# A change to a kernel

A Trainium2 kernel in raw Bass. Each change is traced through the code before it is run; then its result is given, and at the end why.

## The inputs

From the reference program:

~~~python
kernel_name = 'mk_xattn_ffn_d1_seqx_r2_1de055'
~~~

The reference program's inputs, by name, type and shape:

~~~text
x: float32 [2, 1024, 2048]
pos_BxS: int32 [2, 1024]
ctx_1024: float32 [2, 2048, 512]
L0_xattn_attn_read_w: float32 [512, 3, 4]
L0_xattn_attn_read_g: float32 [1536]
L0_xattn_attn_read_b: float32 [1536]
L0_xattn_qkv_w: float32 [3, 512, 512]
L0_xattn_attn_wod_w: float32 [520, 512]
L0_xattn_attn_wab_w: float32 [112, 512]
L0_xattn_attn_wab_b: float32 [112]
L0_xattn_attn_du_w: float32 [512, 8]
L0_xattn_attn_du_b: float32 [512]
L0_xattn_mlp_read_w: float32 [512, 2, 4]
L0_xattn_mlp_read_g: float32 [1024]
L0_xattn_mlp_read_b: float32 [1024]
L0_xattn_mlp_wod_w: float32 [520, 2048]
L0_xattn_mlp_wab_w: float32 [112, 2048]
L0_xattn_mlp_wab_b: float32 [112]
L0_xattn_mlp_du_w: float32 [512, 8]
L0_xattn_mlp_du_b: float32 [512]
L0_ffn_weight_q: int32 [2048, 2048]
L0_ffn_scale: float32 [2048, 32]
L0_ffn_zp: float32 [2048, 32]
L0_ffn_bias: float32 [2048]
~~~

## The kernel

This version passes the check below. Parts that the changes do not touch are left out, as marked.

~~~python
import math
from contextlib import ExitStack
import numpy as np
import concourse.bass as bass
from concourse import mybir
F32 = mybir.dt.float32
F32R = mybir.dt.float32r
I32 = mybir.dt.int32
BF16 = mybir.dt.bfloat16
ALU = mybir.AluOpType
ACT = mybir.ActivationFunctionType
AX = mybir.AxisListType.X
ds = bass.ds
P = 128
B, L, D = 2, 1024, 2048
T = B * L
H, C = 512, 4
# ... lines 18 to 27 left out
TILES = T // P
KD, KH, KM = D // P, H // P, M // P
# ... lines 30 to 43 left out
    def at(self, per=1, extra=0):
# ... lines 45 to 47 left out
    def turn(self, ring, per, extra=0):
# ... lines 49 to 51 left out
def steps(eng, tiles, depth, unroll, body, peel=0, start=0, after=None):
    head = -(-max(depth, peel) // unroll) * unroll
    turns = (tiles - head) // unroll
    for s in range(start, head):
        body(Step(None, s, tiles), s % unroll, lambda d, s=s: 0 <= s - d < tiles)
    if turns:
        with eng.Fori(0, turns) as i:
            base = i * unroll
            for j in range(unroll):
                body(Step(base, head + j, tiles), j, lambda d: True)
    for s in range(head + turns * unroll, tiles + depth):
        body(Step(None, s, tiles), s % unroll, lambda d, s=s: 0 <= s - d < tiles)
        if after is not None and s >= tiles:
            after(s - tiles)
# ... lines 66 to 146 left out
def build_qkv(nc, io, k):
    HD2 = HD // 2
    with ExitStack() as ctx:
# ... lines 150 to 166 left out
        with ExitStack() as c:
# ... lines 168 to 184 left out
            with nc.Block() as block:
# ... lines 186 to 202 left out
                def _(dve):
# ... lines 204 to 233 left out
                    for which, shift in ((0, 0.0), (1, 0.25)):
                        chain(dve.tensor_scalar(turn[:], ang[:], 1 / two_pi, shift, ALU.mult, ALU.add))
                        chain(dve.tensor_scalar(turn[:], turn[:], magic, None, ALU.add))
# ... lines 237 to 239 left out
                        chain(dve.scalar_tensor_tensor(red[:], turn[:], -c1, ang[:], ALU.mult, ALU.add))
                        chain(dve.scalar_tensor_tensor(red[:], turn[:], -c2, red[:], ALU.mult, ALU.add))
                        chain(dve.scalar_tensor_tensor(red[:], turn[:], -c3, red[:], ALU.mult, ALU.add))
                        if which:
                            chain(dve.tensor_scalar(red[:], red[:], math.pi / 2, None, ALU.add))
# ... lines 245 to 323 left out
        with nc.Block() as block:
            @block.sync
            def _(sp):
# ... lines 327 to 349 left out
                steps(sp, TILES, 4, 2, body)
# ... lines 351 to 353 left out
            def _(pool):
                def body(s, p, live):
                    if live(2):
# ... lines 357 to 359 left out
                        pool.tensor_tensor(qk[:], ra[:], rb[:], ALU.add).then_inc(rot, 1)
                steps(pool, TILES, 3, 2, body)
            @block.scalar
            def _(act):
# ... lines 364 to 412 left out
                steps(act, TILES, 3, 2, body)
            @block.tensor
            def _(pe):
# ... lines 416 to 495 left out
                steps(pe, TILES, 3, 2, body)
            @block.vector
            def _(dve):
# ... lines 499 to 504 left out
                def less_mean(s, half):
# ... lines 506 to 510 left out
                    dve.scalar_tensor_tensor(yr[:, tiles].rearrange("p (b t) n -> p b (t n)", b=2),
                                             wsum[:].rearrange("p (h b n) -> p h b n", h=2, b=2)[:, half],
                                             sx[:, 1 - p_of(s), 1:2], psY[:, :, 0:4 * OW], ALU.mult, ALU.add)\
# ... lines 514 to 516 left out
                def x_statistics(s, p):
# ... lines 518 to 524 left out
                    dve.tensor_scalar(sx[:, p, 0:1], sx[:, p, 4:5], EPS, None, ALU.add).then_inc(x_norm, 1)
# ... lines 526 to 528 left out
                def body(s, p, live):
# ... lines 530 to 540 left out
                    if live(1):
# ... lines 542 to 549 left out
                        dve.tensor_scalar(sy[:, 0], mv[:, :, 1], sx[:, 1 - p, 2:3], EPS, ALU.mult, ALU.add).then_inc(y_norm, 1)
# ... lines 551 to 573 left out
                steps(dve, TILES, 3, 2, body)
def build_attention(nc, io, k):
    with ExitStack() as ctx:
# ... lines 577 to 616 left out
        LAST = 4
        with nc.Block() as block:
            @block.sync
            def _(sp):
# ... lines 621 to 645 left out
                steps(sp, HEADS, LAST + 1, RING, body, LAST + 2)
# ... lines 647 to 649 left out
            def _(pe):
# ... lines 651 to 674 left out
                def scoresT(s, slot, j):
# ... lines 676 to 680 left out
                    elif due(s - 2, 2 * PK, 2 * (j - 1)):
# ... lines 682 to 723 left out
                steps(pe, HEADS, LAST, RING, body, LAST + 2)
            @block.vector
            def _(dve):
# ... lines 727 to 765 left out
                steps(dve, HEADS, LAST, RING, body, LAST + 2)
            @block.scalar
            def _(act):
# ... lines 769 to 796 left out
                steps(act, HEADS, LAST, RING, body, LAST + 2)
            @block.gpsimd
            def _(pool):
# ... lines 800 to 815 left out
                steps(pool, HEADS, LAST, RING, body, LAST + 2)
def build_write1(nc, io, k, zone):
# ... lines 818 to 823 left out
    with ExitStack() as ctx:
# ... lines 825 to 934 left out
        ab_mm, pa_ok = sem("ab_mm"), sem("pa_ok")
        dl_mm, dl_ok, d_mm = sem("dl_mm"), sem("dl_ok"), sem("d_mm")
# ... lines 937 to 944 left out
        st_out = [sem(f"st_out{p}") for p in range(2)]
        t_out = [sem(f"t_out{p}") for p in range(2)]
# ... lines 947 to 958 left out
        LAST = 4
        def sync(sp, after):
            def body(s, p, live):
# ... lines 962 to 979 left out
                if live(3):
                    sp.wait_ge(res_ok, count(s - 3, C, C))
                    sp.sem_inc(k["settled"], 1)
                    sp.dma_start(io["hs2"][ds((s - 3).at(P), P), :], res[:, q]).then_inc(st_out[q], 16)
                if live(5):
                    sp.wait_ge(g_ev, count(s - 5, 2, 2))
                    sp.sem_inc(k["settled"], 1)
                    sp.dma_start(io["giT"][ds((s - 5).at(), 1)].rearrange("o p f -> (o p) f"),
                                 gT[:, q].rearrange("p o f -> p (o f)")).then_inc(t_out[q], 16)
            steps(sp, TILES, LAST + 1, 2, body, LAST + 2, after=after)
            for out in st_out + t_out:
                sp.wait_ge(out, 16 * TILES // 2)
        def tensor(pe, after):
            def turn(s, q, j):
# ... lines 994 to 997 left out
                elif j == 1:
# ... lines 999 to 1001 left out
                elif j == 2:
                    pe.wait_ge(pa_ok, count(s - 2, 2, 2))
# ... lines 1004 to 1010 left out
            def product(s, side, live):
# ... lines 1012 to 1014 left out
                elif live(3):
                    pe.wait_ge(t_ev, count(s - 3, 4, 3))
                elif (s - 2).exists():
                    pe.wait_ge(pa_ok, count(s - 2, 2, 2))
# ... lines 1019 to 1025 left out
                mm.then_inc(ab_mm, 1)
            def spread_sums(s):
                if (s - 1).exists():
                    pe.wait_ge(pa_ok, count(s - 1, 2, 1))
# ... lines 1030 to 1033 left out
            def turn_small(s, q, live):
                pe.wait_ge(pa_ok, count(s - 1, 2, 1))
                if live(3):
                    pe.wait_ge(t_ev, count(s - 3, 4, 2))
                elif (s - 2).exists():
# ... lines 1039 to 1051 left out
            def deltas(s):
# ... lines 1053 to 1055 left out
                pe.matmul(psD[:], dlT[:], du[:], start=True, stop=True).then_inc(d_mm, 1)
# ... lines 1057 to 1091 left out
            steps(pe, TILES, LAST, 2, body, LAST + 2, after=after)
        def scalar(act, after):
# ... lines 1094 to 1110 left out
            def take(s, q, side):
                act.wait_ge(ab_mm, count(s - 1, 2, side + 1))
# ... lines 1113 to 1115 left out
                if side == 0:
                    act.activation(pa[:, q, 1:1 + PA], psA[:, 0:PA], ACT.Copy).then_inc(pa_ok, 1)
                else:
                    act.activation(pa[:, q, 1 + PA:], psB[:, 0:PB], ACT.Copy).then_inc(pa_ok, 1)
            def softplus_small(s, q):
                act.wait_ge(pa_ok, count(s - 1, 2, 1))
# ... lines 1122 to 1135 left out
            def softplus(s):
                act.wait_ge(d_mm, count(s - 1, 1, 1))
# ... lines 1138 to 1144 left out
            def gains_of_reads(s, p, o):
                act.wait_ge(g_mm, count(s - 4, 2, o + 1))
                if o == 0 and (s - 6).exists():
                    act.wait_ge(t_out[p], dma_count(s - 6, 2, 1))
# ... lines 1149 to 1153 left out
            def hi_y(s):
                act.wait_ge(o_norm, count(s, 1, 1))
                if (s - 1).exists():
                    act.wait_ge(ab_mm, count(s - 1, 2, 2))
                act.activation(yh[:].rearrange("p t j -> p (t j)"), psA[:], ACT.Copy).then_inc(y_hi, 1)
            def body(s, p, live):
# ... lines 1160 to 1176 left out
                if live(1):
                    softplus_small(s, q)
                    act.wait_ge(dl_mm, count(s - 1, 1, 1))
                    if (s - 2).exists():
                        act.wait_ge(d_mm, count(s - 2, 1, 1))
# ... lines 1182 to 1191 left out
            steps(act, TILES, LAST, 2, body, LAST + 2, after=after)
        def gpsimd(pool, after):
# ... lines 1194 to 1199 left out
            def gates(s, q):
                pool.wait_ge(pa_ok, count(s - 1, 2, 1))
# ... lines 1202 to 1209 left out
                pool.tensor_tensor(gate[:, 0], gate[:, 3], sp_[:, H:], ALU.add).then_inc(sg_ok, 1)
# ... lines 1211 to 1214 left out
                pool.tensor_scalar(gate[:, 1], gate[:, 0], 1e-5, None, ALU.add).then_inc(den_ok, 1)
            def gains(s, q):
                outs = pa[:, q, O0:B0].rearrange("p (s r) -> p s r", r=RH)
                pool.wait_ge(pa_ok, count(s - 1, 2, 2))
# ... lines 1219 to 1232 left out
            def body(s, p, live):
# ... lines 1234 to 1237 left out
                if live(0):
# ... lines 1239 to 1241 left out
                    pool.tensor_tensor(yraw[:], ypart[:, p, 0], ypart[:, p, 1], ALU.add).then_inc(o_ok, 1)
# ... lines 1243 to 1247 left out
            steps(pool, TILES, LAST, 2, body, LAST + 2, after=after)
        def vector(dve):
# ... lines 1250 to 1271 left out
            def update(s, p, c):
# ... lines 1273 to 1277 left out
                dve.tensor_tensor(block_plane(res[:, p], c), bank[:].rearrange("p (t j) -> p t j", j=HD),
                                  g[:, p, c].rearrange("p (t j) -> p t j", j=HD), ALU.add).then_inc(res_ok, 1)
# ... lines 1280 to 1284 left out
            def deltas(s):
                dve.wait_ge(sp_e, count(s - 1, 3, 3))
                dve.scalar_tensor_tensor(psD[:], psD[:], 0.0, sp_[:, 0:H], ALU.max, ALU.add).then_inc(delta_ok, 1)
# ... lines 1288 to 1294 left out
            def skip(s, q):
# ... lines 1296 to 1300 left out
                if (s - 3).exists():
                    dve.wait_ge(t_mm, count(s - 3, 4, 4))
                    dve.wait_ge(st_out[q], dma_count(s - 3, 2, 1))
                dve.tensor_tensor(block_plane(res[:, q], C - 1), psD[:].rearrange("p (t j) -> p t j", j=HD),
                                  plane(hin[:, q], C - 1).rearrange("p (t j) -> p t j", j=HD), ALU.add)\
# ... lines 1306 to 1331 left out
            steps(dve, TILES, LAST, 2, body, LAST + 2)
        return dict(sync=sync, tensor=tensor, scalar=scalar, gpsimd=gpsimd, vector=vector, o_ok=o_ok, o_mm=o_mm,
                    r_mm=r_mm, g_mm=g_mm, g_ok=g_ok, t_ok=t_ok, res_ok=res_ok, t_ev=t_ev, t_out=t_out)
def build_write2(nc, io, k, zone, mlp, stored):
# ... lines 1336 to 1341 left out
    with ExitStack() as ctx:
# ... lines 1343 to 1384 left out
        ab_mm, pa_ok = sem("ab_mm"), sem("pa_ok")
        dl_mm, dl_ok, d_mm = sem("dl_mm"), sem("dl_ok"), sem("d_mm")
# ... lines 1387 to 1392 left out
        st_out = [sem(f"st_out{p}") for p in range(2)]
        t_out = sem("t_out")
# ... lines 1395 to 1404 left out
        LAST = 5
# ... lines 1406 to 1422 left out
        def vector_ahead(dve, i):
# ... lines 1424 to 1447 left out
        def sync(sp, after):
            sp.wait_ge(mlp["mm_u"], CHUNKS * KM)
            sp.wait_ge(mlp["mo_ok"], CHUNKS * KM)
            def body(s, p, live):
# ... lines 1452 to 1454 left out
                    sp.sem_inc(k["settled"], 1)
                    sp.dma_start(hin[:, p], io["hs2"][ds((s - 2).at(P), P), :]).then_inc(h_in[p], 16)
                if live(0):
                    load_y(sp, s)
                if live(4):
                    sp.wait_ge(res_ok, count(s - 4, 1, 1))
                    sp.sem_inc(k["settled"], 1)
                if live(3):
                    sp.dma_start(xin[:], io["xP"][ds((s - 3).at(P), P), :]).then_inc(xin_in, 16)
                if live(4):
                    sp.dma_start(io["x3"][ds((s - 4).at(P), P), :], res[:, p]).then_inc(st_out[p], 16)
                if live(5):
                    sp.wait_ge(t_ev, count(s - 5, 4, 4))
                    sp.sem_inc(k["settled"], 1)
# ... lines 1469 to 1478 stand in the diff
                bank, cols = (psA, slice(0, PA)) if side == 0 else (psB, slice(PA, NW))
                n = cols.stop - cols.start
                if kt == 0:
                    pe.matmul(bank[:, 0:n], c64[:], brow[:, cols], start=True, stop=False)
                for a, b in ((yh, wh), (yh, wl), (yl, wh)):
                    mm = pe.matmul(bank[:, 0:n], a[:, p, kt], b[:, kt, cols], start=False,
                                   stop=(kt == KM - 1 and a is yl))
                if kt == KM - 1:
                    mm.then_inc(ab_mm, 1)
            def turn_small(s):
                pe.wait_ge(pa_ok, count(s - 2, 2, 1))
                pe.wait_ge(one_ok, 3)
                if (s - 5).exists():
                    pe.wait_ge(t_ev, count(s - 5, 4, 3))
                pe.transpose(psT[0][0:S0, 0:P], pa[:, s.off % 2, 0:S0], k["ident"][:]).then_inc(dl_mm, 1)
            def deltas(s):
# ... lines 1495 to 1497 left out
                pe.matmul(psT[1][:], dlT[:], du[:], start=True, stop=True).then_inc(d_mm, 1)
            def turn(s, live, j):
# ... lines 1500 to 1503 left out
                elif j == 1:
# ... lines 1505 to 1512 left out
            def body(s, p, live):
                q = 1 - p
                if live(1):
                    pe.wait_ge(y_hi, count(s - 1, 2, 2))
                    pe.wait_ge(y_lo, count(s - 1, 2, 2))
                    if (s - 2).exists():
                        pe.wait_ge(pa_ok, count(s - 2, 2, 1))
                    multiply(q, 0, 0)
                    multiply(q, 1, 0)
                    if (s - 2).exists():
                        pe.wait_ge(pa_ok, count(s - 2, 2, 2))
                    multiply(q, 0, 1)
                    multiply(q, 1, 1)
                if live(2):
                    turn_small(s)
                for kt in range(2, KM - 2):
                    if live(1):
                        multiply(q, kt, 0)
# ... lines 1531 to 1536 stand in the diff
                if live(1):
                    multiply(q, KM - 2, 0)
                if live(4):
                    turn(s, live, 2)
                    turn(s, live, 3)
                if live(1):
                    multiply(q, KM - 1, 0)
                    multiply(q, KM - 2, 1)
                    multiply(q, KM - 1, 1)
            steps(pe, TILES, LAST, 2, body, LAST + 1, after=after)
        def hi_y(act, s, p, half):
            part = slice(half * KM // 2, (half + 1) * KM // 2)
            if half == 0:
                act.wait_ge(y_in, dma_count(s, 1, 1))
                if s.reg is None and s.off < 2:
                    act.wait_ge(mlp["mm_u"], 7 * KS + 3)
# ... lines 1553 to 1559 stand in the diff
                if (s - 4).exists():
                    act.wait_ge(g_ok, count(s - 4, 2, 2))
                act.wait_ge(ab_mm, count(s - 2, 2, 1))
                act.activation(pa[:, p, 1:1 + PA], psA[:, 0:PA], ACT.Copy).then_inc(pa_ok, 1)
                act.wait_ge(ab_mm, count(s - 2, 2, 2))
                act.activation(pa[:, p, 1 + PA:], psB[:, 0:PB], ACT.Copy).then_inc(pa_ok, 1)
            def softplus(s, p):
                act.wait_ge(d_mm, count(s - 2, 1, 1))
                if (s - 3).exists():
                    act.wait_ge(delta_ok, count(s - 3, 1, 1))
                    act.wait_ge(sg_ok, count(s - 3, 1, 1))
                act.activation(sp_[:, 0:H], psT[1][:], ACT.Abs).then_inc(sp_e, 1)
                act.wait_ge(pa_ok, count(s - 2, 2, 1))
                act.activation(sp_[:, H:], pa[:, p, A0:O0], ACT.Abs).then_inc(sp_e, 1)
# ... lines 1574 to 1589 left out
                act.activation(xn[:], res[:, p], ACT.Identity, scale=st[:, 4:5], bias=st[:, 5:6]).then_inc(xn_ok, 1)
            def evacuate(s, j):
                act.wait_ge(t_mm, count(s - 4, 4, j + 1))
                if j == 0 and (s - 5).exists():
                    act.wait_ge(t_out, dma_count(s - 5, 1, 1))
                act.activation(hT[:, 4 * j:4 * j + 4].rearrange("p t j -> p (t j)"), psT[j % 2][:], ACT.Copy)\
                   .then_inc(t_ev, 1)
            def body(s, p, live):
                if live(2):
                    take(s, p)
                if live(0):
                    hi_y(act, s, p, 0)
                if live(2):
                    act.wait_ge(dl_mm, count(s - 2, 1, 1))
# ... lines 1604 to 1609 stand in the diff
                    softplus(s, p)
                if live(4):
                    normalise(s, p)
                    evacuate(s, 0)
                    evacuate(s, 1)
                if live(2):
                    act.wait_ge(ab_ok, count(s - 2, 1, 1))
                    ab = flat(psAB[:, 0:C - 1])
                    act.activation(ab, ab, ACT.Exp, scale=-1.0).then_inc(bar_ok, 1)
                if live(4):
# ... lines 1620 to 1626 stand in the diff
                if s.reg is None and s.off < 2 and half == 0:
                    pool.wait_ge(mlp["mm_u"], 7 * KS + 5)
                pool.tensor_tensor(yl[:, p, part], yraw[:, part], yh[:, p, part], ALU.subtract).then_inc(y_lo, 1)
            def gates(s, p):
                pool.wait_ge(pa_ok, count(s - 2, 2, 2))
                pool.sem_inc(k["settled"], 1)
                pool.tensor_scalar(gate[:, 3], pa[:, p, A0:O0], 0.0, None, ALU.max).then_inc(relu_ok, 1)
                pool.wait_ge(sp_e, count(s - 2, 4, 4))
                pool.wait_ge(relu_ok, count(s - 2, 1, 1))
                if (s - 3).exists():
                    pool.wait_ge(ab_ok, count(s - 3, 1, 1))
                pool.tensor_tensor(gate[:, 0], gate[:, 3], sp_[:, H:], ALU.add).then_inc(sg_ok, 1)
                pool.wait_ge(sg_ok, count(s - 2, 1, 1))
                pool.sem_inc(k["settled"], 1)
                pool.tensor_scalar(gate[:, 1], gate[:, 0], 1e-5, None, ALU.add).then_inc(den_ok, 1)
                pool.wait_ge(inv_ok, count(s - 2, 1, 1))
                pool.tensor_tensor(gate[:, 3], gate[:, 2], pa[:, p, B0:K0], ALU.mult).then_inc(gate_ok, 1)
            def gains(s, p):
                outs = pa[:, p, O0:B0].rearrange("p (s r) -> p s r", r=RH)
                pool.wait_ge(gate_ok, count(s - 2, 1, 1))
                if (s - 3).exists():
                    pool.wait_ge(sub_ok, count(s - 3, 2, 1))
                pool.tensor_tensor(slots(g[:]), spread(outs.unsqueeze(1), P, C - 1, HS, RH),
                                   rows16(gate[:, 3], C - 1), ALU.mult).then_inc(g_ok, 1)
                if (s - 3).exists():
                    pool.wait_ge(prod_ok, count(s - 3, 1, 1))
                pool.tensor_tensor(t[:, C - 1].rearrange("p (s r) -> p s r", r=RH), outs,
                                   spread(pa[:, p, K0:].unsqueeze(1), P, HS, RH), ALU.mult).then_inc(g_ok, 1)
                pool.wait_ge(g_ok, count(s - 2, 2, 2))
                pool.wait_ge(h_in[p], dma_count(s - 2, 2, 1))
                pool.tensor_tensor(cells(t[:, 0:C - 1]), planes(hin[:, p], blocks=True)[:, 0:C - 1], cells(g[:]),
                                   ALU.subtract).then_inc(t_ok, 1)
            def body(s, p, live):
                if live(0):
                    lo_y(s, p, 0)
                    lo_y(s, p, 1)
# ... lines 1663 to 1670 stand in the diff
                dve.wait_ge(bar_ok, count(s - 3, 1, 1))
                dve.wait_ge(t_ok, count(s - 3, 1, 1))
                dve.tensor_tensor(flat(psAB[:]), flat(psAB[:]), flat(t[:]), ALU.mult).then_inc(prod_ok, 1)
                dve.wait_ge(prod_ok, count(s - 3, 1, 1))
                dve.tensor_tensor(flat(psAB[:, 0:C - 1]), flat(psAB[:, 0:C - 1]), flat(g[:]), ALU.add)\
                   .then_inc(sub_ok, 1)
                dve.wait_ge(h_in[q], dma_count(s - 3, 2, 1))
                dve.tensor_tensor(psAB[:, C - 1].rearrange("p (t j) -> p t j", j=HD),
                                  psAB[:, C - 1].rearrange("p (t j) -> p t j", j=HD),
                                  planes(hin[:, q], blocks=True)[:, C - 1], ALU.add).then_inc(sub_ok, 1)
                dve.wait_ge(sub_ok, count(s - 3, 2, 2))
                dve.wait_ge(xin_in, dma_count(s - 3, 1, 1))
                if (s - 5).exists():
                    dve.wait_ge(xn_ok, count(s - 5, 1, 1))
                    dve.wait_ge(st_out[q], dma_count(s - 5, 2, 1))
                dve.tensor_tensor(res[:, q], flat(psAB[:]), xin[:], ALU.add).then_inc(res_ok, 1)
# ... lines 1687 to 1695 left out
            def gates(s, p):
                if (s - 3).exists():
                    dve.wait_ge(res_ok, count(s - 3, 1, 1))
                dve.wait_ge(sp_e, count(s - 2, 4, 4))
                dve.scalar_tensor_tensor(psAB[:, C - 1], psT[1][:], 0.0, sp_[:, 0:H], ALU.max, ALU.add)\
                   .then_inc(delta_ok, 1)
                dve.wait_ge(den_ok, count(s - 2, 1, 1))
                dve.reciprocal(gate[:, 2], gate[:, 1]).then_inc(inv_ok, 1)
                dve.wait_ge(delta_ok, count(s - 2, 1, 1))
                delta = psAB[:, C - 1].rearrange("p (s r) -> p s r", r=RH)
                dve.tensor_tensor(slots(psAB[:, 0:C - 1]), spread(delta.unsqueeze(1), P, C - 1, HS, RH),
                                  rows16(gate[:, 0], C - 1), ALU.mult).then_inc(ab_ok, 1)
            def body(s, p, live):
                if live(3):
# ... lines 1710 to 1715 stand in the diff
        first = Step(None, 0, TILES)
# ... lines 1717 to 1723 stand in the diff
        _, _, sem = allocators(nc, ctx, "s4_")
        sb = shelf(nc, "s4_", zone["S"], zone["W"])
        raw = sb("m_raw", [P, 2, 2 * KH, P])
        wraw = sb("m_wraw", [P, 2, 2 * KH, P])
        sil = sb("m_sil", [P, 2, CH * P])
        mo = sb("m_mo", [P, 2, CH * P])
        sb = shelf(nc, "s4_", zone["W"], zone["XB"])
        w = [(sb(f"m_wh{i}", [P, 2 * KH, P], F32R), sb(f"m_wl{i}", [P, 2 * KH, P], F32R)) for i in range(KS)]
        xs = []
        for name in ("XA", "XB"):
            sb = shelf(nc, "s4_", zone[name], zone[name] + zone["half"])
            xs.append((sb(f"m_xh{name}", [P, CH, 2 * KH, P], F32R), sb(f"m_xl{name}", [P, CH, 2 * KH, P], F32R)))
        g0, u1, u0, g1 = banks(nc, "s4_", ("m_psG0", [P, 512]), ("m_psU1", [P, 512]), ("m_psU0", [P, 512]),
                               ("m_psG1", [P, 512]))
# ... lines 1738 to 1745 left out
        ahead = {UNITS - 8: (0,), UNITS - 7: (1,), UNITS - 6: (2, 3), UNITS - 5: (4,), UNITS - 4: (5,), UNITS - 3: (6, 7)}
# ... lines 1747 to 1755 left out
        def load_reads(sp, j):
# ... lines 1757 to 1761 left out
            sp.wait_ge(w1["t_out"][tile % 2], 16 * (tile // 2 + 1))
# ... lines 1763 to 1775 left out
        def hi_x(act, j):
            chunk = j // CH
            act.wait_ge(r_in[j % 2], 16 * (j // 2 + 1))
            if chunk >= 2:
                act.wait_ge(mm_u, KS * (chunk - 1))
            act.activation(xs[chunk % 2][0][:, j % CH], raw[:, j % 2], ACT.Copy).then_inc(x_hi, 1)
        def lo_x(eng, j):
            chunk = j // CH
            eng.wait_ge(x_hi, j + 1)
            eng.tensor_tensor(xs[chunk % 2][1][:, j % CH], raw[:, j % 2], xs[chunk % 2][0][:, j % CH], ALU.subtract)\
               .then_inc(x_lo, 1)
# ... lines 1787 to 1803 left out
        def scalar_ahead(act, i):
            if i == 0:
                hi_x(act, 0)
                hi_w(act, 0)
            if i == 1:
                hi_x(act, 1)
                hi_w(act, 1)
            if i == 2:
                hi_x(act, 2)
                hi_x(act, 3)
                hi_w(act, 2)
                gate(act, 0)
        def gpsimd_ahead(pool, i):
            if i == 1:
                lo_x(pool, 0)
                lo_w(pool, 0)
                lo_x(pool, 1)
                lo_w(pool, 1)
            if i == 2:
                lo_x(pool, 2)
                lo_x(pool, 3)
        def unit(pe, u):
            half, chunk, m = parts(u)
            xh, xl = xs[chunk % 2]
            if chunk == 0:
                pe.wait_ge(w_lo, KS * half + m + 1)
            if m == 0:
                pe.wait_ge(x_lo, CH * (u // KS + 1))
            if u == 0:
                pe.wait_ge(w1["res_ok"], C * TILES)
                pe.wait_ge(w1["t_ev"], 4 * TILES)
            for side, bank, done, freed in ((0, psG, mm_g, sil_ok), (1, psU, mm_u, mo_ok)):
                if u >= 2:
                    pe.wait_ge(freed, u - 1)
                for i in range(KH):
                    kt = side * KH + i
                    for a, b in ((w[m][0], xh), (w[m][0], xl), (w[m][1], xh)):
                        mm = pe.matmul(bank[u % 2][:], a[:, kt], b[:, :, kt], start=(i == 0 and a is w[m][0] and b is xh),
                                       stop=(i == KH - 1 and a is w[m][1]))
                mm.then_inc(done, 1)
        def tensor_ahead(pe, i):
            if i == 2:
                unit(pe, 0)
        def sync(sp, load_w2, load_y):
            for u in range(UNITS):
                if u + 4 < KS:
                    load_weights(sp, u + 4)
                if u < UNITS - KS and 1 <= u % KS <= CH:
# ... lines 1852 to 1860 left out
                if u == UNITS - 3:
# ... lines 1862 to 1866 left out
            for p in range(2):
                sp.wait_ge(mo_out[p], 16 * UNITS // 2)
        def tensor(pe):
            for u in range(1, UNITS):
                unit(pe, u)
        def scalar(act, hi_w2, hi_y):
            for u in range(UNITS):
                if u:
                    gate(act, u)
                if u + 3 < KS:
                    hi_w(act, u + 3)
                if u < UNITS - KS and 1 <= u % KS <= CH:
                    hi_x(act, CH * (u // KS + 1) + u % KS - 1)
                if 1 <= u - (CHUNKS - 1) * KS < KS:
                    hi_w(act, KS + u - 1 - (CHUNKS - 1) * KS)
                if u == CHUNKS * KS:
                    hi_w(act, KM - 1)
                for i in ahead.get(u, ()):
                    hi_w2(act, i)
                if u == UNITS - 2:
                    hi_y(act, 0)
                    hi_y(act, 1)
        def vector(dve, lo_w2):
            lo_w(dve, 2)
            for u in range(UNITS):
                dve.wait_ge(sil_ok, u + 1)
                dve.wait_ge(mm_u, u + 1)
                if u >= 2:
                    dve.wait_ge(mo_out[u % 2], 16 * (u // 2))
                dve.tensor_tensor(mo[:, u % 2], psU[u % 2][:], sil[:, u % 2], ALU.mult).then_inc(mo_ok, 1)
                if u + 3 < KS:
                    lo_w(dve, u + 3)
                if u < UNITS - KS and 1 <= u % KS <= CH:
                    lo_x(dve, CH * (u // KS + 1) + u % KS - 1)
                if 1 <= u - (CHUNKS - 1) * KS < KS:
                    lo_w(dve, KS + u - 1 - (CHUNKS - 1) * KS)
                if u == CHUNKS * KS:
                    lo_w(dve, KM - 1)
                if u - 3 in made:
                    plane["less_zero"](dve, made.index(u - 3))
                if u - 4 in made:
                    plane["times_scale"](dve, made.index(u - 4))
                for i in ahead.get(u, ()):
                    lo_w2(dve, i)
        return dict(sync=sync, tensor=tensor, scalar=scalar, vector=vector, sync_ahead=sync_ahead, tensor_ahead=tensor_ahead,
                    scalar_ahead=scalar_ahead, gpsimd_ahead=gpsimd_ahead, mm_u=mm_u, mo_ok=mo_ok, x_lo=x_lo, w_lo=w_lo)
# ... lines 1913 to 1947 left out
def build_ffn(nc, io, k, zone, w2):
    UNITS = C * TILES
    PAIRS = KD // 2
    GR = P // (G // C)
    FROM = 4
    with ExitStack() as ctx:
# ... lines 1954 to 1957 left out
        xb = sb("f_xb", [P, 2, H])
        fb = sb("f_fb", [P, D])
# ... lines 1960 to 1974 left out
        xb_in = [sem(f"xb_in{p}") for p in range(2)]
        y_out = [sem(f"y_out{p}") for p in range(2)]
        first_in = [sem(f"first_in{i}") for i in range(PAIRS)]
# ... lines 1978 to 1981 left out
        x_hi, x_lo, mm_ok, b_ok, y_ok, fb_in = (sem(n) for n in ("x_hi", "x_lo", "mm_ok", "b_ok", "y_ok", "fb_in"))
# ... lines 1983 to 2003 left out
            sp.dma_start(q[:, n % 4], io["wq"][v]).then_inc(q_in[n % 4], 16)
        def load_x(sp, u):
            tile = u % TILES
            if u < TILES:
                sp.wait_ge(w2["t_out"], 16 * (tile + 1))
            if u >= 3:
                sp.wait_ge(mm_ok, u - 2)
            sp.dma_start(xl[u % 3][:].bitcast(F32).rearrange("p t j -> p (t j)"), io["xnT"][tile]).then_inc(x_in[u % 3], 16)
        def load_base(sp, u):
            tile, c = u % TILES, u // TILES
            if u < TILES:
                sp.wait_ge(w2["st_out"][tile % 2], 16 * (tile // 2 + 1))
            if u >= 2:
                sp.wait_ge(y_out[u % 2], 16 * (u // 2))
# ... lines 2018 to 2047 stand in the diff
            act.wait_ge(x_in[u % 3], 16 * (u // 3 + 1))
            if u >= 2:
                act.wait_ge(mm_ok, u - 1)
            act.activation(xh[:, u % 2], xl[u % 3][:].bitcast(F32), ACT.Copy).then_inc(x_hi, 1)
        def lo_x(dve, u):
            dve.wait_ge(x_hi, u + 1)
            dve.tensor_tensor(xl[u % 3][:], xl[u % 3][:].bitcast(F32), xh[:, u % 2], ALU.subtract).then_inc(x_lo, 1)
        def hi_first(act, i):
            act.wait_ge(first_in[i], 16)
            part = slice(2 * i, 2 * i + 2)
            act.activation(wh0[:, part], wl0[:, part].bitcast(F32), ACT.Copy).then_inc(first_hi, 1)
        def lo_first(dve, i):
            part = slice(2 * i, 2 * i + 2)
# ... lines 2061 to 2073 left out
            n = v - KD
            dve.wait_ge(q_in[n % 4], 16 * (n // 4 + 1))
            if n % 4 == 0:
                dve.wait_ge(sz_in[n // 4 % 2], 32 * (n // 8 + 1))
            dve.tensor_tensor(w[:, n % 4], q[:, n % 4], sz[:, n // 4 % 2, 1], ALU.subtract).then_inc(less_ok, 1)
        def times_scale(pool, v):
            n = v - KD
            pool.wait_ge(less_ok, n + 1)
            pool.tensor_tensor(w[:, n % 4], w[:, n % 4], sz[:, n // 4 % 2, 0], ALU.mult).then_inc(w_ok, 1)
        def made_in(u):
            c, tile = u // TILES, u % TILES
            if c + 1 == C or not FROM <= tile < FROM + PAIRS:
                return ()
            return tuple((c + 1) * KD + 2 * (tile - FROM) + i for i in range(2))
# ... lines 2088 to 2099 stand in the diff
                    hi_piece(act, v)
        def finish(dve, u):
            dve.wait_ge(mm_ok, u + 1)
            dve.wait_ge(b_ok, u + 1)
            dve.tensor_tensor(xb[:, u % 2], psF[u % 2][:], xb[:, u % 2], ALU.add).then_inc(y_ok, 1)
        def vector_ahead(dve, i):
            if i == 0:
# ... lines 2107 to 2118 stand in the diff
                if u + 2 < UNITS:
# ... lines 2120 to 2131 stand in the diff
            c, tile = u // TILES, u % TILES
            pe.wait_ge(x_lo, u + 1)
            if u >= 2:
                pe.wait_ge(y_ok, u - 1)
            else:
                pe.wait_ge(w2["pa_ok"], 2 * TILES)
            if c and tile == 0:
                pe.wait_ge(w_lo, c * KD)
            out = psF[u % 2]
            for kt in range(KD):
                if u == 0 and kt % 2 == 0:
                    pe.wait_ge(first_lo, kt // 2 + 1)
                pe.matmul(out[:], xh[:, u % 2, kt], high(c, kt), start=(kt == 0), stop=False)
# ... lines 2145 to 2160 stand in the diff
    zone = {"slot": slot, "half": half, "S": base, "W": base + 3 * slot}
    zone["XB"] = zone["W"] + KS * slot
    zone["XA"] = zone["XB"] + half
    zone["E"] = zone["XA"] + half
    zone["end"] = nc.sbuf_top // 32 * 32
    w1 = build_write1(nc, io, k, zone)
    plane = build_plane(nc, io, k, zone)
    mlp = build_mlp(nc, io, k, zone, w1, plane)
    w2 = build_write2(nc, io, k, zone, mlp, plane)
    ffn = build_ffn(nc, io, k, zone, w2)
    with nc.Block() as block:
        @block.sync
        def _(sp):
            w1["sync"](sp, lambda i: mlp["sync_ahead"](sp, i))
            mlp["sync"](sp, w2["sync_ahead"], w2["load_y"])
            w2["sync"](sp, lambda i: ffn["sync_ahead"](sp, i))
            ffn["sync"](sp)
        @block.tensor
# ... lines 2179 to 2202 stand in the diff
                        ("mlpT", (TILES, P, M)), ("oT", (2, HEADS * HD, L)), ("oS", (HEADS, L)), ("oR", (HEADS, L)), ("hsD", (T, D)), ("wF", (P, KD * H)),
                        ("xnT", (TILES, P, D)), ("x3", (T, D))):
        io[name] = nc.dram_tensor(name, shape, F32).ap()
    TAKEN.clear()
    with ExitStack() as ctx:
        k = build_constants(nc, ctx, io)
        with ExitStack() as ctx_v:
            allocate_values(nc, ctx_v, k)
            build_qkv(nc, io, k)
            build_attention(nc, io, k)
        retire(nc, k["settled"])
        build_middle(nc, io, k)
def kernel(x, pos_BxS, ctx_1024, L0_xattn_attn_read_w, L0_xattn_attn_read_g, L0_xattn_attn_read_b, L0_xattn_qkv_w,
           L0_xattn_attn_wod_w, L0_xattn_attn_wab_w, L0_xattn_attn_wab_b, L0_xattn_attn_du_w, L0_xattn_attn_du_b,
# ... lines 2217 to 2264 left out
    io = {n: nc.dram_tensor(n, v.shape, mybir.dt.from_np(v.dtype), kind="ExternalInput").ap() for n, v in arrays.items()}
# ... lines 2266 to 2269 left out
~~~

## The check

Each version is built for the chip and then run in the instruction-level simulator with its race detector on. The run must end, and the outputs must be finite and agree with the reference within bounds. A version can fail by a data race, a semaphore race, a deadlock, NaN or inf, wrong values, a read of memory that it has not written, or a refusal by the build. The simulator fills memory that was never written with NaN and refuses most reads of bytes that still belong to an earlier tile. The race detector takes semaphore waits and drains, with what follows from them, as order. Queue order serves between TensorE's matmuls and transposes, except in the row-tile case below; on another engine it does not order a compute instruction's write after an earlier compute instruction's read, whatever the distance. It also counts as data races, when nothing orders them, two engines on one PSUM bank and 32-partition quadrant, reads included; two matmuls from different row tiles of one tiling mode into one bank and quadrant; and two Pool instructions in which different Q7 cores both read or both write the same 16 partitions, the cores being counted from each operand's start partition. A wait on an engine's compute instruction covers its earlier compute instructions. Most reads of SBUF or PSUM bytes last written under another tensor's name are refused, padding included.

## Change 1, to the kernel above

~~~diff
--- before.py
+++ after.py
@@ -1469,10 +1469,11 @@
                     sp.dma_start(io["xnT"][ds((s - 5).at(), 1)].rearrange("o p f -> (o p) f"),
                                  hT[:].rearrange("p t j -> p (t j)")).then_inc(t_out, 16)
             steps(sp, TILES, LAST + 1, 2, body, LAST + 2, start=1, after=after)
+        def drained(sp):
             sp.wait_ge(t_out, 16 * TILES)
             for out in st_out:
                 sp.wait_ge(out, 16 * TILES // len(st_out))
-        def tensor(pe, after):
+        def tensor(pe, after, amid):
             pe.wait_ge(prep, 4)
             pe.wait_ge(w_lo, parts)
             def multiply(p, kt, side):
@@ -1531,6 +1532,8 @@
                         multiply(q, kt, 1)
                     if kt == 6 and live(2):
                         deltas(s)
+                        if not live(1):
+                            amid()
                     if kt == 12 and live(4):
                         turn(s, live, 0)
                         turn(s, live, 1)
@@ -1553,7 +1556,7 @@
             if (s - 2).exists():
                 act.wait_ge(ab_mm, count(s - 2, 2, 2))
             act.activation(yh[:, p, part], yraw[:, part], ACT.Copy).then_inc(y_hi, 1)
-        def scalar(act, after):
+        def scalar(act, after, amid):
             act.add_instruction(mybir.InstLoadActFuncSet(
                 name=nc.get_next_instruction_name(), engine=mybir.EngineType.Activation, act_func_set_id=EXP_LN_SET))
             def take(s, p):
@@ -1604,6 +1607,8 @@
                     if (s - 3).exists():
                         act.wait_ge(d_mm, count(s - 3, 1, 1))
                     act.activation(dlT[:], psT[0][0:S0, 0:P], ACT.Copy).then_inc(dl_ok, 1)
+                    if not live(1):
+                        amid()
                 if live(0):
                     hi_y(act, s, p, 1)
                 if live(2):
@@ -1620,7 +1625,7 @@
                     evacuate(s, 2)
                     evacuate(s, 3)
             steps(act, TILES, LAST, 2, body, LAST + 1, start=1, after=after)
-        def gpsimd(pool):
+        def gpsimd(pool, after):
             def lo_y(s, p, half):
                 part = slice(half * KM // 2, (half + 1) * KM // 2)
                 pool.wait_ge(y_hi, count(s, 2, half + 1))
@@ -1663,8 +1668,8 @@
                 if live(2):
                     gates(s, p)
                     gains(s, p)
-            steps(pool, TILES, LAST, 2, body, LAST + 1)
-        def vector(dve, after):
+            steps(pool, TILES, LAST, 2, body, LAST + 1, after=after)
+        def vector(dve, after, amid):
             dve.wait_ge(mlp["mm_u"], CHUNKS * KM)
             dve.memset(pa[:, :, 0:1], 1.0).then_inc(one_ok, 1)
             def update(s, q):
@@ -1710,6 +1715,8 @@
                     update(s, 1 - p)
                 if live(2):
                     gates(s, p)
+                    if not live(1):
+                        amid()
                 if live(3):
                     statistics(s, 1 - p)
             steps(dve, TILES, LAST, 2, body, LAST + 1, after=after)
@@ -1717,7 +1724,7 @@
         return dict(sync=sync, tensor=tensor, scalar=scalar, gpsimd=gpsimd, vector=vector, sync_ahead=sync_ahead,
                     scalar_ahead=scalar_ahead, vector_ahead=vector_ahead, load_y=lambda sp: load_y(sp, first),
                     hi_y=lambda act, half: hi_y(act, first, 0, half),
-                    ab_mm=ab_mm, pa_ok=pa_ok, d_mm=d_mm, t_out=t_out, st_out=st_out)
+                    ab_mm=ab_mm, pa_ok=pa_ok, t_out=t_out, st_out=st_out, drained=drained)
 def build_mlp(nc, io, k, zone, w1, plane):
     UNITS = CHUNKS * KM
     with ExitStack() as ctx:
@@ -2018,30 +2025,36 @@
             sp.dma_start(xb[:, u % 2], io["x3"][tile * P:(tile + 1) * P, c * H:(c + 1) * H]).then_inc(xb_in[u % 2], 16)
         def sync_ahead(sp, i):
             if i == 0:
+                sp.wait_ge(w2["ab_mm"], 2 * (TILES - 1))
+                load_x(sp, 0)
+            if i == 1:
                 sp.wait_ge(w2["ab_mm"], 2 * TILES)
-                load_x(sp, 0)
                 for pair in range(PAIRS):
                     load_first(sp, pair)
                 load_x(sp, 1)
-            if i == 1:
+                load_base(sp, 0)
                 sp.dma_start(fb[:], io["fbias"]).then_inc(fb_in, 16)
-                load_base(sp, 0)
                 load_base(sp, 1)
                 load_x(sp, 2)
-            if i == 2:
                 load_x(sp, 3)
+            if 2 <= i < 5:
+                serve(sp, i - 2)
+        def serve(sp, u):
+            c, tile = u // TILES, u % TILES
+            sp.wait_ge(y_ok, u + 1)
+            sp.dma_start(io["y"][tile * P:(tile + 1) * P, c * H:(c + 1) * H], xb[:, u % 2]).then_inc(y_out[u % 2], 16)
+            if u + 2 < UNITS:
+                load_base(sp, u + 2)
+            if u + 4 < UNITS:
+                load_x(sp, u + 4)
         def sync(sp):
-            for u in range(UNITS):
+            w2["drained"](sp)
+            for u in range(3, UNITS):
                 c, tile = u // TILES, u % TILES
                 if FROM <= tile < FROM + PAIRS and c + 1 < C:
                     for v in range(2):
                         load_piece(sp, (c + 1) * KD + 2 * (tile - FROM) + v)
-                sp.wait_ge(y_ok, u + 1)
-                sp.dma_start(io["y"][tile * P:(tile + 1) * P, c * H:(c + 1) * H], xb[:, u % 2]).then_inc(y_out[u % 2], 16)
-                if u and u + 3 < UNITS:
-                    load_x(sp, u + 3)
-                if u + 2 < UNITS:
-                    load_base(sp, u + 2)
+                serve(sp, u)
             for p in range(2):
                 sp.wait_ge(y_out[p], 16 * UNITS // 2)
         def hi_x(act, u):
@@ -2088,12 +2101,15 @@
         def scalar_ahead(act, i):
             if i == 0:
                 hi_x(act, 0)
-                for pair in range(PAIRS):
-                    hi_first(act, pair)
-            if i < 3:
-                hi_x(act, i + 1)
+            elif i < 3:
+                hi_x(act, i + 2)
+        def scalar_amid(act):
+            for pair in range(PAIRS):
+                hi_first(act, pair)
+            hi_x(act, 1)
+            hi_x(act, 2)
         def scalar(act):
-            for u in range(2, UNITS):
+            for u in range(3, UNITS):
                 if u + 2 < UNITS:
                     hi_x(act, u + 2)
                 for v in made_in(u):
@@ -2107,12 +2123,15 @@
                 lo_x(dve, 0)
                 for pair in range(PAIRS):
                     lo_first(dve, pair)
+                lo_x(dve, 1)
             elif i < 3:
-                finish(dve, i - 1)
-            if i < 3:
-                lo_x(dve, i + 1)
+                finish(dve, i)
+                lo_x(dve, i + 2)
+        def vector_amid(dve):
+            finish(dve, 0)
+            lo_x(dve, 2)
         def vector(dve):
-            for u in range(2, UNITS):
+            for u in range(3, UNITS):
                 for v in made_in(u):
                     less_zero(dve, v)
                 finish(dve, u)
@@ -2120,12 +2139,18 @@
                     lo_x(dve, u + 2)
                 for v in made_in(u):
                     lo_piece(dve, v)
+        def with_bias(pool, u):
+            c = u // TILES
+            pool.wait_ge(xb_in[u % 2], 16 * (u // 2 + 1))
+            pool.tensor_tensor(xb[:, u % 2], xb[:, u % 2], fb[:, c * H:(c + 1) * H], ALU.add).then_inc(b_ok, 1)
+        def gpsimd_ahead(pool, i):
+            if i == 0:
+                pool.wait_ge(fb_in, 16)
+            if i < 2:
+                with_bias(pool, i)
         def gpsimd(pool):
-            pool.wait_ge(fb_in, 16)
-            for u in range(UNITS):
-                c = u // TILES
-                pool.wait_ge(xb_in[u % 2], 16 * (u // 2 + 1))
-                pool.tensor_tensor(xb[:, u % 2], xb[:, u % 2], fb[:, c * H:(c + 1) * H], ALU.add).then_inc(b_ok, 1)
+            for u in range(2, UNITS):
+                with_bias(pool, u)
                 for v in made_in(u):
                     times_scale(pool, v)
         def unit(pe, u):
@@ -2145,16 +2170,18 @@
                 pe.matmul(out[:], xh[:, u % 2, kt], low(c, kt), start=False, stop=False)
                 mm = pe.matmul(out[:], xl[u % 3][:, kt], high(c, kt), start=False, stop=(kt == KD - 1))
             mm.then_inc(mm_ok, 1)
+        def tensor_amid(pe):
+            unit(pe, 0)
+            unit(pe, 1)
         def tensor_ahead(pe, i):
-            if i == 0:
-                unit(pe, 0)
-            if i < 3:
+            if 1 <= i < 3:
                 unit(pe, i + 1)
         def tensor(pe):
             for u in range(4, UNITS):
                 unit(pe, u)
         return dict(sync=sync, tensor=tensor, scalar=scalar, gpsimd=gpsimd, vector=vector, sync_ahead=sync_ahead,
-                    tensor_ahead=tensor_ahead, scalar_ahead=scalar_ahead, vector_ahead=vector_ahead)
+                    tensor_ahead=tensor_ahead, scalar_ahead=scalar_ahead, vector_ahead=vector_ahead, gpsimd_ahead=gpsimd_ahead,
+                    tensor_amid=tensor_amid, scalar_amid=scalar_amid, vector_amid=vector_amid)
 def build_middle(nc, io, k):
     base = -(-nc.sbuf_base // 32) * 32
     slot, half = 8 * 1024, 32 * 1024
@@ -2179,24 +2206,24 @@
         def _(pe):
             w1["tensor"](pe, lambda i: mlp["tensor_ahead"](pe, i))
             mlp["tensor"](pe)
-            w2["tensor"](pe, lambda i: ffn["tensor_ahead"](pe, i))
+            w2["tensor"](pe, lambda i: ffn["tensor_ahead"](pe, i), lambda: ffn["tensor_amid"](pe))
             ffn["tensor"](pe)
         @block.scalar
         def _(act):
             w1["scalar"](act, lambda i: mlp["scalar_ahead"](act, i))
             mlp["scalar"](act, w2["scalar_ahead"], w2["hi_y"])
-            w2["scalar"](act, lambda i: ffn["scalar_ahead"](act, i))
+            w2["scalar"](act, lambda i: ffn["scalar_ahead"](act, i), lambda: ffn["scalar_amid"](act))
             ffn["scalar"](act)
         @block.gpsimd
         def _(pool):
             w1["gpsimd"](pool, lambda i: mlp["gpsimd_ahead"](pool, i))
-            w2["gpsimd"](pool)
+            w2["gpsimd"](pool, lambda i: ffn["gpsimd_ahead"](pool, i))
             ffn["gpsimd"](pool)
         @block.vector
         def _(dve):
             w1["vector"](dve)
             mlp["vector"](dve, w2["vector_ahead"])
-            w2["vector"](dve, lambda i: ffn["vector_ahead"](dve, i))
+            w2["vector"](dve, lambda i: ffn["vector_ahead"](dve, i), lambda: ffn["vector_amid"](dve))
             ffn["vector"](dve)
 def build(nc, io):
     for name, shape in (("qkT", (2, 2, HEADS * HD, L)), ("hs2", (T, D)), ("giT", (TILES, P, 2 * H)),
~~~

### Trace

**Step 1. Hunks in order.**
- w2 `sync`: the final `t_out`/`st_out` waits move to a new `drained`.
- w2 `tensor`, `scalar`, `vector`: each gets `amid()` under live(2) and not live(1).
- w2 `gpsimd`: gets `after`.
- w2's dict drops `d_mm` and adds `drained`.
- ffn `sync_ahead`: `load_x(0)` now follows `ab_mm` 2*(TILES-1), the rest moves to i==1, and `serve` handles units 0..2 at i=2..4.
- ffn `sync`: starts at 3, after `drained`.
- ffn `scalar`, `vector`, `gpsimd`, `tensor`: units are redistributed over ahead, amid and main. Among those touched are xl, xh, wh0, wl0, xb, fb, psF, `x_hi`, `x_lo`, `mm_ok`, `b_ok`, `y_ok`.
- `build_middle`: passes the lambdas.

**Step 2. When do the hooks fire?**
TILES = 16. For w2's compute engines depth is 5 and peel 6, so head = 6, turns = 5, and the tail is s = 16..20 with `after(0..4)`. SP has depth 6, so its tail is s = 16..21 with `after(0..5)`. live(2) without live(1) needs s-2 < 16 and s-1 >= 16, so only s = 17. At the head, s = 2 has live(1). In the Fori the lambda gives True. Each `amid` therefore runs once. On PE the guard `kt == 6` lies inside the kt loop and also fires once.

**Step 3. Is each unit handled once, in order?**
- PE: amid 0,1; after(1) 2; after(2) 3; main 4..63.
- ACT `hi_x`: after(0) 0; amid 1,2; after(1) 3; after(2) 4; main u=3 gives 5 onward.
- DVE `lo_x`: after(0) 0,1; amid 2; then 3, 4; main from 5. `finish`: amid 0; then 1, 2; main from 3.
- Pool bias: 0, 1, then 2..63.
- SP `load_x`: 0; 1,2,3; `serve(u)` adds u+4, giving 4..63. `load_base`: 0,1, then u+2. Stores: 0..2, then 3..63.

Nothing is missing or doubled. `made_in` is empty below tile 4, so starting loops at 3 loses no piece.

**Step 4. Can the s=16 part block?**
SP at i=0 waits for `ab_mm` 30, and tile 14's products were issued by PE at s=15. `load_x(0)` also waits for `t_out` 16, long met. ACT's `hi_x(0)` follows. DVE's after(0) runs `lo_x(0)`, then eight `lo_first`, then `lo_x(1)`. These need `first_hi` and `x_hi` 2 from ACT's amid at s=17. Does that amid need DVE past s=16? Before it ACT runs `take` (g_ok of tile 13, ab_mm 32), `dl_mm` of tile 15, `d_mm` of tile 14 and the dlT copy. PE's `turn_small` needs pa_ok of tile 15 and `t_ev` count(12,4,3), which ACT gave at s=16. None needs DVE's s=17, so this cycle is open.

**Step 5. Pool blocks in after(0) on `fb_in` and `xb_in[0]`. Who feeds it?**
SP does, at i=1. SP's s=17 body needs res_ok of tile 13 (DVE update at s=16, with t_ok from Pool's s=15) and t_ev of tile 12 (ACT s=16). At i=1 it waits for ab_mm 32, given by PE at s=16. `load_base(0)`, fb and `load_base(1)` are issued before `load_x(3)`, the only one that waits on `mm_ok`. Pool's own s=17 work is not needed for any of that, so Pool proceeds to gates of tile 15.

**Step 6. Does SP's `load_x(3)` (mm_ok >= 1) stop something unit 0 needs?**
Unit 0 needs x_lo 1, first_lo 8 and pa_ok 32. All come from DVE after(0), ACT amid and `take`, with their loads issued earlier at i=0 and i=1. Unit 1 needs x_lo 2, the last DVE instruction of after(0), fed by `hi_x(1)`. ACT's `hi_x(2)` needs mm_ok 1 and x_in[2], and `load_x(2)` precedes `load_x(3)`. So it clears.

**Step 7. The rest of s=17.**
DVE update of tile 14 needs xin of tile 14, loaded in SP's s=17 body before the hook. Gates of tile 15 need sp_e from ACT's softplus, after amid, and den_ok from Pool. Neither waits for DVE's own amid. ACT then evacuates tile 13 after t_out of tile 12, also in SP's s=17 body. DVE amid: `finish(0)` has mm_ok 1 and b_ok 1; `lo_x(2)` has x_hi 3. PE after(1), unit 2: x_lo 3 and y_ok 1 come from that amid. `finish(1)` needs b_ok 2, Pool after(1), with xb_in[1] already issued. ACT `hi_x(3)` needs mm_ok 2 and x_in[0] 32.

**Step 8. s=18 to 20.**
SP's s=18 body loads xin of tile 15 before `serve(0)`; that needs y_ok 1, then y_out[0] 16, and `load_x(4)` needs mm_ok 2, unit 1. DVE's `finish(2)` needs b_ok 3, from Pool's main loop: Pool has nothing live after s=17, and xb_in[0] 32 comes from `serve(0)`. PE unit 3 needs y_ok 2. `serve(1)` asks for mm_ok 3 and `serve(2)` for y_ok 3 and mm_ok 4. t_ev of tile 15 comes from ACT s=19, whose statistics were written by DVE at s=18 before `finish(2)`. Later, `serve(u)` waits for mm_ok u+2; unit u+1 needs x_lo u+2 and y_ok u, both earlier, and where its tile is 0 and c > 0 also w_lo. A middle value: u=30 waits mm_ok 32. At u=60, u+4 = 64 is skipped.

**Step 9. Slots and counts.**
`load_x(u)` rewrites xl[u%3] after unit u-3. `hi_x(u)` rewrites xh[u%2] after unit u-2. `load_base(u)` waits for the complete earlier store, and each parity semaphore has one DMA in flight, so the shared-count hazard in the Trainium skill's DMA page does not arise. `drained` runs before main, and loads before it carry their own t_out and st_out waits. Stores of x3 are gated per parity by DVE's st_out wait.

**Step 10. PSUM.**
Units 0 and 1 wait for pa_ok 32, so both psA and psB reads are complete. psF's bank assignment is left out; that wait is unchanged, but the units now precede the transposes of tile 13 instead of its small ones. Before the change unit 0 already ran with psT and psAB in use, so the printed waits fit psF on the psA/psB banks. By the Trainium skill's PSUM page a collision needs the same bank and quadrant, and no such pair appears on the printed lines.

**Step 11. The weakened wait.**
`load_x(0)` writes xl[0] after ab_mm 30, and through it `hi_x(0)` writes xh[:,0], while tile 15's products may still read yh[:,1], yl[:,1] and weights. Their placement is left out. Tile 14 has parity 0, so parity-0 halves are free at 30 and tile 15 uses parity 1. Only slot 0 is touched that early; slot 1, slot 2 and wl0 stay behind 32. If xl[0] lay over yraw, Pool's `lo_y(15)` would be unordered with the load; no printed line shows such an overlap. The question stays with unseen layout.

**Step 12. The name `d_mm`.**
It is dropped from the dict. No printed ffn line reads w2["d_mm"]; ffn's printed uses are ab_mm, pa_ok, t_out, st_out and drained. The omitted lines cannot be judged. New operands are legal: Pool touches only xb and fb in SBUF, partitions starting alike.

**Step 13. Weighing.**
No cycle, lost unit or miscounted wait turned up. The riskiest access is the DMA into xl[0] with hi_x(0) behind it, closed by `sp.wait_ge(w2["ab_mm"], 2 * (TILES - 1))` if slot 0 lies over parity-0 data or nothing. Were it to fail, a data race there would come first. The forecast is a pass.

Verdict before the run: it passes the check (chance of passing: 77 in 100).

### Result

The version passed the check. It also gave the right result on a Trainium2 chip.

## Why change 1 passed

A near version failed with a data race:

~~~text
RaceCondition: Single-core race (core 0)
READ(s6_f_xb_4808) without proper synchronization with prior op WRITE(s6_f_xb_4808) that updates s6_xb_in1 to 48, but this READ only waited on s6_xb_in1 >= 32 since its last clear or decrement (176 increments before that are not counted). Both are SDMA packets (numbered per (queue, engine) ring, over the whole run, in the order their producers registered them): prior is packets on HWDGE queue of SP (qSPDynamicHW) engines 0,1,2,3,4,5,6,7,8,9,10,11,12,13,14,15 (#802 on engine 0); current is packets on HWDGE queue of SP (qSPDynamicHW) engines 0,1,2,3,4,5,6,7,8,9,10,11,12,13,14,15 (#804 on engine  [cut]
[cut]
~~~

From that version to this one:

~~~diff
--- before.py
+++ after.py
@@ -2038,5 +2038,5 @@
                 load_x(sp, 2)
                 load_x(sp, 3)
-            if i >= 2:
+            if 2 <= i < 5:
                 serve(sp, i - 2)
         def serve(sp, u):
~~~

The easiest place to break is the handover on SP from `after` to `ffn["sync"]`. SP runs `steps` with depth `LAST + 1` = 6 over 16 tiles, so its tail is s = 16..21 and the callback gets i = 0..5, one call more than the compute engines get. The line `if 2 <= i < 5:` turns i = 2, 3, 4 into `serve` 0, 1, 2. The main loop `range(3, UNITS)` continues at 3, so each unit is served once.

The near version had `if i >= 2:`, so i = 5 also ran `serve(sp, 3)`. That call stores `xb[:, 1]` and issues `load_base(sp, 5)`, the third load on that parity: 16 × 3 = 48 on `xb_in1`. The main loop then ran `serve(sp, 3)` again. Its wait, `y_ok` 4, was already met and reaches back through `b_ok` 4 only to `xb_in1` 32. The repeated store thus reads `xb[:, 1]` while the load for unit 5 writes it. The message names this buffer, 48 against 32, and two SP DMAs.

The rule comes from the DMA skill page and the message: a DMA that touches bytes an earlier DMA writes needs that DMA to be known complete, here by its full count of 48 on `xb_in1`, and sharing a queue alone gives no order. With one `serve` per unit, the next store of a slot waits for `y_ok` of the later unit, which includes that load.

The trace in hindsight. The forecast was right. Steps 2 and 3 decided it: SP's `after(0..5)` was counted and each unit found handled once. The trace never named `i < 5` as the guard against the sixth call, and step 13 ranked `load_x(0)` riskiest instead.

One step is false. Step 10: "precede the transposes of tile 13 instead of its small ones". The old unit 0, in `after(0)`, preceded `turn_small` at s = 17, which is tile 15's.

Steps 10, 11 and 12 rested on left-out lines. The pass settles for the simulator the early write of `xl[0]`, the `psF` banks and the dropped `d_mm`. The given chip result was right too.

To carry over. When work moves from a main loop into a pipeline's tail callbacks, count the callback indices separately for each engine, since a deeper pipeline gives an extra call. Then check that the callback bound and the main loop's start meet without repeating a unit.
